# A change to a kernel

A Trainium2 kernel in raw Bass. Each change is traced through the code before it is run; then its result is given, and at the end why.

## The inputs

From the reference program:

~~~python
kernel_name = 'mk_xattn_seq_d1_seqx_r2_4d67ff'
_drawn_inputs = setup_inputs
def setup_inputs(seed: int=0):
    np.random.seed(seed)
    _w = jnp.asarray
    def _rec_inputs():
        import jax
        import jax.numpy as jnp
        _rk = jax.random.key(seed)
        x = -0.0002928 + 1 * jax.random.normal(jax.random.fold_in(_rk, 1), (8, 224, 512), jnp.float32)
        _lenS = 224 - jax.random.randint(jax.random.fold_in(_rk, 7), (8,), 0, max(1, 224 // 4) + 1, jnp.int32)
        _lenS2 = 750 - jax.random.randint(jax.random.fold_in(_rk, 8), (8,), 0, max(1, 750 // 4) + 1, jnp.int32)
        _ctx_1024P = jax.random.normal(jax.random.fold_in(_rk, 11), (8, 16, 512), jnp.float32)
        _ctx_1024c = jax.random.dirichlet(jax.random.fold_in(_rk, 511), 0.3 * jnp.ones((16,), jnp.float32), (8, 750))
        _ctx_1024t = jnp.einsum('bsk,bkd->bsd', _ctx_1024c, _ctx_1024P)
        _ctx_1024t = _ctx_1024t * jax.lax.rsqrt(jnp.mean(jnp.square(_ctx_1024t)) + 1e-12) * 0.953939
        ctx_1024 = -1.39393e-06 + 0.999914 * (_ctx_1024t + 0.3 * jax.random.normal(jax.random.fold_in(_rk, 611), (8, 750, 512), jnp.float32))
        return (x, ctx_1024)
    x, ctx_1024 = _rec_inputs()
    def _L0_xattn_setup():
        import jax, jax.numpy as jnp
        import numpy as np
        D_MODEL = 512
        HEADS = 16
        D_K = D_MODEL // HEADS
        key = jax.random.key(seed)
        ks = jax.random.split(key, 12)
        B, S = (2, 1024)
        s = 1.0 / np.sqrt(D_MODEL)
        return {'queries': jax.random.normal(ks[0], (B, S, D_MODEL), jnp.float32), 'keys': jax.random.normal(ks[1], (B, S, D_MODEL), jnp.float32), 'values': jax.random.normal(ks[2], (B, S, D_MODEL), jnp.float32), 'Wq': jax.random.normal(ks[3], (D_MODEL, D_MODEL), jnp.float32) * s, 'bq': jnp.zeros((D_MODEL,), jnp.float32), 'Wk': jax.random.normal(ks[4], (D_MODEL, D_MODEL), jnp.float32) * s, 'bk': jnp.zeros((D_MODEL,), jnp.float32), 'Wv': jax.random.normal(ks[5], (D_MODEL, D_MODEL), jnp.float32) * s, 'bv': jnp.zeros((D_MODEL,), jnp.float32), 'Wo': jax.random.normal(ks[6], (D_MODEL, D_MODEL), jnp.float32) * s, 'bo': jnp.zeros((D_MODEL,), jnp.float32), 'gamma': jnp.ones((D_MODEL,), jnp.float32), 'beta': jnp.zeros((D_MODEL,), jnp.float32)}
    _L0_xattn_all = _L0_xattn_setup()
    _L0_xattn_in = {k: v for k, v in _L0_xattn_all.items() if k in ('Wq', 'bq', 'Wk', 'bk', 'Wv', 'bv', 'Wo', 'bo', 'gamma', 'beta')}
    del _L0_xattn_all
    return {'x': x, 'ctx_1024': ctx_1024, 'L0_xattn_Wq': _L0_xattn_in['Wq'], 'L0_xattn_bq': _L0_xattn_in['bq'], 'L0_xattn_Wk': _L0_xattn_in['Wk'], 'L0_xattn_bk': _L0_xattn_in['bk'], 'L0_xattn_Wv': _L0_xattn_in['Wv'], 'L0_xattn_bv': _L0_xattn_in['bv'], 'L0_xattn_Wo': _L0_xattn_in['Wo'], 'L0_xattn_bo': _L0_xattn_in['bo'], 'L0_xattn_gamma': _L0_xattn_in['gamma'], 'L0_xattn_beta': _L0_xattn_in['beta']}
def setup_inputs(seed=0):
    import zlib
    import numpy as np
    out = dict(_drawn_inputs(seed))
    spreads = {'L0_xattn_bq': (0.0, 0.422),
     'L0_xattn_bk': (0.0, 0.8),
     'L0_xattn_bv': (0.0, 0.1),
     'L0_xattn_bo': (0.0, 0.1),
     'L0_xattn_gamma': (1.0, 0.2),
     'L0_xattn_beta': (0.0, 0.1)}
    factors = {}
    for name, (base, spread) in spreads.items():
        noise = np.random.default_rng([zlib.crc32(name.encode()), seed]).standard_normal(out[name].shape)
        drawn = base * np.exp(spread * noise) if base else spread * noise
        out[name] = jnp.asarray(drawn.astype(out[name].dtype))
    for name, factor in factors.items():
        out[name] = (out[name] * factor).astype(out[name].dtype)
    return out
~~~

## The kernel

This version passes the check below. Parts that the changes do not touch are left out, as marked.

~~~python
from contextlib import ExitStack
import concourse.bass as bass
from concourse import mybir
F32 = mybir.dt.float32
F16 = mybir.dt.float16
ALU = mybir.AluOpType
ACT = mybir.ActivationFunctionType
AX = mybir.AxisListType
WSCALE = 16.0
DMA = 16
def build(nc, x, ctx_tokens, Wq, bq, Wk, bk, Wv, bv, Wo, bo, gamma, beta, out):
    B, NQ, D = x.shape
    NK = ctx_tokens.shape[1]
    HEADS = 16
    DK = D // HEADS
    P = 128
    DT = D // P
    QP = NQ // 2
    KT = 6
    KP = NK // KT
    KH = NK // 2
    HG = P // DK
    UNITS = HEADS // HG
    UNIT = 2 * HG
    STEPS = UNIT * UNITS
    LAST = B - 1
    SCORE_SCALE = 1.0 / (WSCALE * WSCALE * float(DK) ** 0.5)
    SPLIT_ROWS = ((0, 0), (1, 0), (0, 1))
# ... lines 29 to 68 stand in the diff
        known = isinstance(b, int)
        found = dict(OWN) if not known or b < B else {}
        found.update(NEXT if not known or b < LAST else {})
        found.update(OUTPUT if not known or b > 0 else {})
        return found
    def is_last(u):
        return isinstance(u, int) and u == NU - 1
    def vector_sums(n):
        return isinstance(n, int) and n in VECTOR_HEADS
    def sums_on_gpsimd(n):
        return n - sum(i < n for i in VECTOR_HEADS) if isinstance(n, int) else n
    def has_next(b):
        return NEXT.items() <= tasks_of(b).items()
    def has_output(b):
        return OUTPUT.items() <= tasks_of(b).items()
    def iteration_tasks(b):
        found, splits = {}, 0
        for place, (s, t) in enumerate(sorted(tasks_of(b).items())):
            found[s] = (t, place, splits)
            splits += t[0] in SPLIT_KINDS
        return found
    def tasks_before(b):
        if isinstance(b, int):
            return PRO + sum(len(tasks_of(i)) for i in range(b))
        return PRO - len(OUTPUT) + (len(OWN) + len(NEXT) + len(OUTPUT)) * b
# ... lines 94 to 104 stand in the diff
        def psum(name, shape):
# ... lines 106 to 116 stand in the diff
        ctx_in = sb("ctx_in", [P, KT, D])
        x_in = sb("x_in", [P, 2, D])
        ctxT = sb("ctxT", [P, 2, DT, NK], F16)
        xT = sb("xT", [P, 2, DT, NQ], F16)
        KQ = NK + NQ
        Kc, Qc = slice(0, NK), slice(NK, KQ)
        parts = sb("parts", [P, UNITS, 2, KQ], F16)
        stacks = sb("stacks", [STACK_ROWS + HG, UNITS, HG, KQ], F16)
        v = [sb(f"v{p}", [P, KT, D]) for p in range(2)]
# ... lines 126 to 132 stand in the diff
        ones = sb("ones", [P, DK])
        recip = sb("recip", [P, NQ])
        attn_sums = sb("attn_sums", [P, 2, NQ])
        attn = sb("attn", [P, NQ])
# ... lines 137 to 142 left out
        rstd = sb("rstd", [P, 2])
        eps = sb("eps", [P, 1])
        minus_half = sb("minus_half", [P, 1])
        bias_rows = y[0:3 * DT, 0, 0:P]
# ... lines 147 to 153 stand in the diff
        stacked = [[sem(f"stacked{g}_{h}") for h in range(HG)] for g in range(UNITS)]
        stored = sem("stored")
        scores_ready, maxima_turned, scoresT_ready = sem("scores_ready"), sem("maxima_turned"), sem("scoresT_ready")
# ... lines 157 to 163 stand in the diff
        stats_ready, mean_ready, centered, bias_ready = sem("stats_ready"), sem("mean_ready"), sem("centered"), sem("bias_ready")
        ones_ready, ident_zero, ident_ready = sem("ones_ready"), sem("ident_zero"), sem("ident_ready")
        pick_zero, pick_ready = sem("pick_zero"), sem("pick_ready")
        pair_sums_ready, two_sums_ready, head_sums_ready = sem("pair_sums_ready"), sem("two_sums_ready"), sem("head_sums_ready")
        const_ready, resid_ready, var_eps_ready, rstd_ready = sem("const_ready"), sem("resid_ready"), sem("var_eps_ready"), sem("rstd_ready")
        y_scaled, y_ready = sem("y_scaled"), sem("y_ready")
        def need(eng, s, value):
            if not isinstance(value, int) or value > 0:
                eng.wait_ge(s, value)
# ... lines 173 to 181 left out
        def unit_before(b, g, back):
            u = UNITS * b + g - back
            return u if not isinstance(u, int) or 0 <= u < NU else None
        def due(stage, b, s):
            if isinstance(b, int) and b == B:
                return [(u, u % UNITS) for u in TAIL if TAIL[u].get(stage) == s]
            back, at = STAGES[stage]
            u = unit_before(b, s // UNIT, back)
            return [(u, (s // UNIT - back) % UNITS)] if s % UNIT == at and u is not None else []
        def head_and_tiles(u, piece):
            if is_last(u):
                return piece % HG, piece // HG
# ... lines 194 to 199 stand in the diff
        def split_views(t, bank, part):
            kind = t[0]
            if kind == "ctxT":
                i = t[1]
# ... lines 204 to 209 left out
            g = t[1]
            if kind == "K":
                return parts[:, g, part, KH * t[2]:KH * t[2] + KH], bank[:, 0:KH], bias16["k"][:, g:g + 1]
            return parts[:, g, 1 - part, Qc], bank[:, 0:NQ], bias16["q"][:, g:g + 1]
# ... lines 214 to 223 stand in the diff
                sp.dma_start(resid[0:QP], dram(x, b).rearrange("(q p) d -> p q d", p=QP)).then_inc(resid_loaded, DMA)
            def fill_stack(g):
                for h in range(HG):
                    rows_of_h = slice(DK * h, DK * h + DK)
                    for r, (q_part, k_part) in enumerate(SPLIT_ROWS):
                        to = slice(DK * r, DK * r + DK)
                        if q_part != k_part:
                            sp.dma_start(stacks[to, g, h, :], parts[rows_of_h, g, k_part, :]).then_inc(stacked[g][h], DMA)
                        else:
                            sp.dma_start(stacks[to, g, h, Kc], parts[rows_of_h, g, k_part, Kc]).then_inc(stacked[g][h], DMA)
                            sp.dma_start(stacks[to, g, h, Qc], parts[rows_of_h, g, 1 - q_part, Qc]).then_inc(stacked[g][h], DMA)
            def store(b, q):
                sp.dma_start(dram(out, b).rearrange("(q p) d -> p q d", p=QP)[:, q], y[0:QP, q]).then_inc(stored, DMA)
# ... lines 237 to 248 stand in the diff
            load_w("v", Wv)
# ... lines 250 to 257 stand in the diff
            fill_stack(1)
            load_resid(0)
            def iteration(b, parity):
                tasks = iteration_tasks(b)
# ... lines 262 to 294 stand in the diff
        def _(pe):
            def project_output(q, bank, tiles, batch):
                for k in tiles:
                    if k == 0:
                        pe.wait_ge(attn_low_saved, UNITS * batch + UNITS - 1)
                    if k == UNITS - 1:
                        pe.wait_ge(attn_low_saved, UNITS * batch + UNITS)
                    for a, c in ((0, 0), (0, 1), (1, 0)):
                        last = nc.tensor.matmul(bank[0:QP, :], attn_parts[:, a, k, QP * q:QP * q + QP], wT["o"][:, c, k, :],
                                                start=(k == 0 and (a, c) == (0, 0)), stop=(k == UNITS - 1 and (a, c) == (1, 0)))
                return last
# ... lines 306 to 315 stand in the diff
                    pe.wait_ge(x_loaded, DMA * (batch + 1))
                    for k in range(DT):
                        last = nc.tensor.transpose(bank[:, QP * k:QP * k + QP], x_in[0:QP, t[1], P * k:P * k + P], ident[0:QP, 0:QP])
                elif kind == "W":
                    pe.wait_ge(w_loaded[t[1]], DMA)
                    for f in range(DT):
                        last = nc.tensor.transpose(bank[:, P * f:P * f + P], w_in[:, "qkvo".index(t[1]), f, P * t[2]:P * t[2] + P], ident[:])
                elif kind == "O":
                    last = project_output(t[1], bank, range(UNITS), batch)
                else:
                    first, n_mm = True, 3 * DT
                    for k in range(DT):
                        for a, c in ((0, 0), (0, 1), (1, 0)):
                            if kind == "K":
                                g, half = t[1], t[2]
                                dst, lhsT, rhs = bank[:, 0:KH], wT["k"][:, a, k, P * g:P * g + P], ctxT[:, c, k, KH * half:KH * half + KH]
                            elif kind == "Q":
                                g = t[1]
                                dst, lhsT, rhs = bank[:, 0:NQ], wT["q"][:, a, k, P * g:P * g + P], xT[:, c, k, :]
                            else:
                                i = t[1]
                                dst, lhsT, rhs = bank[0:KP, :], ctxT[:, a, k, KP * i:KP * i + KP], wT["v"][:, c, k, :]
                            n_mm -= 1
                            last = nc.tensor.matmul(dst, lhsT, rhs, start=first, stop=(n_mm == 0))
                            first = False
                last.then_inc(task_ready, 1)
            def scores(s, batch):
# ... lines 343 to 357 stand in the diff
                                               ident[0:QP, 0:QP])
                last.then_inc(maxima_turned, 1)
            def scores_keymajor(u, g, piece):
                h, j = head_and_tiles(u, piece)
# ... lines 362 to 367 left out
                for i in range(2):
                    k = 2 * j + i
                    last = nc.tensor.matmul(ps_scoresT[0:KP, piece % 2, NQ * i:NQ * i + NQ],
                                            stacks[:, g, h, KP * k:KP * k + KP], stacks[:, g, h, Qc],
                                            start=True, stop=True)
                last.then_inc(scoresT_ready, 1)
# ... lines 374 to 381 stand in the diff
                    c = DK * h
                    last = nc.tensor.matmul(ps_attn[c:c + DK, 0:NQ], v[of_batch][0:KP, k, P * g + c:P * g + c + DK],
                                            probsT[0:KP, g % 2, h, k, :], start=(k == 0), stop=(k == KT - 1),
                                            tile_position=(0, c))
                last.then_inc(attn_ready, 1)
# ... lines 387 to 400 stand in the diff
                if isinstance(u, int):
                    need(pe, last_sums_ready, sum(n < HG * (u + 1) for n in VECTOR_HEADS))
                for h in range(HG):
                    c = DK * h
                    last = nc.tensor.matmul(ps_attn[c:c + DK, SUMS:SUMS + NQ], ones[0:KP, :], head_sums[0:KP, g % 2, h, :],
                                            start=True, stop=True, tile_position=(0, c))
# ... lines 407 to 424 stand in the diff
            def iteration(b, parity):
                tasks = iteration_tasks(b)
                before = tasks_before(b)
                for s in range(STEPS):
                    g = s // UNIT
                    if has_step(b, s + 1):
                        scores((s + 1) % STEPS, b if s < STEPS - 1 else b + 1)
                    u = unit_before(b, g, 1)
                    if u is not None:
                        if s % UNIT == 0:
# ... lines 435 to 440 stand in the diff
                    for u, g_u in due("sum_keys", b, s):
                        sum_keys(u, g_u)
                    if isinstance(b, int) and b == B:
                        for k in range(KT):
                            if s == 4 + k:
# ... lines 446 to 460 stand in the diff
            def high_part(t, n, bank):
                if t[0] not in SPLIT_KINDS:
                    return
                act.wait_ge(task_ready, n + 1)
                dst, src, b16 = split_views(t, bank, 0)
                if b16 is not None:
                    nc.scalar.activation(dst, src, ACT.Identity, bias=b16).then_inc(high_saved, 1)
                else:
                    nc.scalar.activation(dst, src, ACT.Copy, scale=WSCALE if t[0] == "W" else 1.0).then_inc(high_saved, 1)
            def save_maxima(u, g):
                act.wait_ge(maxima_turned, u + 1)
                nc.scalar.activation(stacks[STACK_ROWS:STACK_ROWS + HG, g, :, Qc],
                                     ps_scoresT[0:HG, 0:1, 0:NQ].broadcast_to([HG, HG, NQ]),
                                     ACT.Copy, scale=1.0 / MAX_SCALE).then_inc(maxima_saved, 1)
            def exp(u, g, piece):
# ... lines 476 to 479 left out
                    need(act, pair_sums_ready, HG * (u - 1))
                nc.scalar.activation(probsT[0:KP, g % 2, h, 2 * j:2 * j + 2, :].rearrange("p k q -> p (k q)"),
                                     ps_scoresT[0:KP, piece % 2, 0:2 * NQ], ACT.Exp, scale=SCORE_SCALE).then_inc(probs_ready, 1)
# ... lines 483 to 489 stand in the diff
                if task_n is not None:
                    act.wait_ge(task_ready, task_n)
                nc.scalar.activation(attn_parts[:, 0, g, :], attn[:], ACT.Identity,
                                     bias=bias16["v"][:, g:g + 1]).then_inc(attn_high_saved, 1)
# ... lines 494 to 496 left out
                high_part(t, n, pro_banks[n % PRO_BANKS])
            def iteration(b, parity):
                tasks = iteration_tasks(b)
                before = tasks_before(b)
                for s in range(STEPS):
# ... lines 502 to 508 stand in the diff
                    if u is not None:
                        if s % UNIT == 0:
                            save_maxima(u, (g - 1) % UNITS)
# ... lines 512 to 518 left out
        def _(dve):
            def save_task(t, n, splits, bank, batch, parity):
                kind = t[0]
                if kind in SPLIT_KINDS:
                    dst, src, b16 = split_views(t, bank, 1)
                    high = split_views(t, bank, 0)[0]
                    dve.wait_ge(high_saved, splits + 1)
                    if kind == "W":
                        nc.vector.scalar_tensor_tensor(dst, src, WSCALE, high, ALU.mult, ALU.subtract).then_inc(task_saved, 1)
                    elif b16 is not None:
                        nc.vector.scalar_tensor_tensor(dst, src, b16, high, ALU.add, ALU.subtract).then_inc(task_saved, 1)
                    else:
                        nc.vector.tensor_tensor(dst, src, high, ALU.subtract).then_inc(task_saved, 1)
                elif kind == "V":
                    dve.wait_ge(task_ready, n + 1)
                    nc.vector.tensor_copy(v[parity][0:KP, t[1]], bank[0:KP, :]).then_inc(task_saved, 1)
                else:
                    q = t[1]
                    dve.wait_ge(task_ready, n + 1)
                    if q == 0:
                        dve.wait_ge(resid_ready, 2 * (batch + 1))
                    nc.vector.scalar_tensor_tensor(y[0:QP, q], bank[0:QP, :], 1.0 / (WSCALE * WSCALE), resid[0:QP, q],
                                                   ALU.mult, ALU.add).then_inc(task_saved, 1)
                    dve.wait_ge(task_saved, n + 1)
                    nc.vector.bn_stats(stats[0:QP, q], y[0:QP, q]).then_inc(stats_ready, 1)
            def mean_of(q):
                nc.vector.bn_aggr(mean_var[0:QP, q], stats[0:QP, q]).then_inc(mean_ready, 1)
            def center(q, batch):
                dve.wait_ge(rstd_ready, 2 * batch + q + 1)
                nc.vector.tensor_scalar(y[0:QP, q], y[0:QP, q], mean_var[0:QP, q, 0:1], rstd[0:QP, q:q + 1],
                                        ALU.subtract, ALU.mult).then_inc(centered, 1)
            def gamma_beta(q, batch):
                dve.wait_ge(centered, 2 * batch + q + 1)
# ... lines 552 to 567 stand in the diff
                dve.wait_ge(attn_copied, u + 1)
                nc.vector.reciprocal(recip[:, cols], attn_sums[:, 1, cols]).then_inc(recip_ready, 1)
            def scale_attn(u):
# ... lines 571 to 574 left out
            def sum_head(u, g, h):
                dve.wait_ge(probs_ready, PIECES * u + 3 * h + 3)
                nc.vector.tensor_reduce(head_sums[0:KP, g % 2, h, :], probsT[0:KP, g % 2, h].rearrange("p k q -> p q k"),
                                        AX.X, ALU.add).then_inc(last_sums_ready, 1)
# ... lines 579 to 582 left out
            nc.vector.memset(top[:], 0.0).then_inc(top_zero, 1)
            splits = 0
            for n, t in enumerate(prologue):
# ... lines 586 to 598 stand in the diff
                for s in range(STEPS):
                    T = STEPS * b + s
                    g = s // UNIT
# ... lines 602 to 615 stand in the diff
                            sum_head(u, (g - back) % UNITS, h)
                    for half in range(2):
                        for u, _ in due(("invert", half), b, s):
# ... lines 619 to 623 left out
                    last = isinstance(b, int) and b == B
                    wait_for_rstd = 4 if last else 3
# ... lines 626 to 632 left out
        def _(pool):
# ... lines 634 to 643 left out
            for g in range(UNITS):
                k_rows = stacks[STACK_ROWS:STACK_ROWS + HG, g, :, Kc]
                last = nc.gpsimd.affine_select(out=k_rows, in_=k_rows, compare_op=ALU.not_equal, fill=-MAX_SCALE,
# ... lines 647 to 714 left out
~~~

## The check

Each version is built for the chip and then run in the instruction-level simulator with its race detector on. The run must end, and the outputs must be finite and agree with the reference within bounds. A version can fail by a data race, a semaphore race, a deadlock, NaN or inf, wrong values, a read of memory that it has not written, or a refusal by the build. The simulator fills memory that was never written with NaN and refuses most reads of bytes that still belong to an earlier tile.

## Change 1, to the kernel above

~~~diff
--- before.py
+++ after.py
@@ -29,40 +29,40 @@
     STACK_ROWS = DK * len(SPLIT_ROWS)
     STACK_DMAS = 4
     CTX_PARTS = (slice(0, 112), slice(112, KP))
-    HALVES = 2 * STEPS
-    RING = 3
-    BANK = [i % RING for i in range(HALVES)]
-    BANK[-1] = 1
+    BANK_COLS = 512
+    RING = 2
     PIECES = 3 * HG
     WARM_UP = 8
     MAX_SCALE = 1024.0
     NU = B * UNITS
     VECTOR_HEADS = (HG * (NU - 1) - 2, HG * (NU - 1) - 1)
     assert QP * 2 == NQ and KP * KT == NK and UNITS % 2 == 0 and STACK_ROWS + HG <= P and KT == 6
-    OWN = {0: ("K", 2, 0), 1: ("V", 0), 2: ("K", 2, 1), 3: ("Q", 2), 4: ("K", 3, 0), 5: ("V", 1), 8: ("K", 3, 1),
-           9: ("V", 2), 11: ("V", 3), 12: ("Q", 3), 14: ("V", 4), 17: ("V", 5)}
-    NEXT = {6: ("ctxT", 0), 10: ("ctxT", 1), 13: ("ctxT", 2), 15: ("K", 0, 0), 16: ("K", 1, 0), 18: ("ctxT", 3),
-            19: ("ctxT", 4), 20: ("xT", 0), 21: ("ctxT", 5), 22: ("xT", 1), 23: ("K", 0, 1), 25: ("Q", 0),
-            27: ("K", 1, 1), 29: ("Q", 1)}
-    OUTPUT = {24: ("O", 0), 26: ("O", 1)}
-    assert all(len(t) % 2 == 0 for t in (OWN, NEXT, OUTPUT))
+    VISIT = 1
+    OWN = {0: ("K", 2, 1), 3: ("K", 3, 1), 4: ("Q", 2), 5: ("V", 3), 7: ("V", 4), 8: ("Q", 3), 11: ("V", 5)}
+    NEXT = {2: ("ctxT", 0), 6: ("ctxT", 1), 10: ("ctxT", 2), 12: ("xT", 0), 13: ("K", 0, 0), 14: ("ctxT", 3), 15: ("V", 0),
+            16: ("ctxT", 4), 19: ("K", 1, 0), 20: ("ctxT", 5), 22: ("V", 1), 23: ("xT", 1), 24: ("K", 0, 1), 26: ("Q", 0),
+            27: ("V", 2), 28: ("Q", 1), 29: ("K", 1, 1), 30: ("K", 2, 0), 31: ("K", 3, 0)}
+    OUTPUT = {18: ("O", 0), 21: ("O", 1)}
+    TASK_BANKS = 2
+    VISIT_BANK = VISIT % TASK_BANKS
+    EARLY_V = [t[1] for t in NEXT.values() if t[0] == "V"]
+    assert OWN.keys() | NEXT.keys() | OUTPUT.keys() == {s for s in range(STEPS) if s % UNIT != VISIT} and UNIT % TASK_BANKS == 0
     assert not OWN.keys() & NEXT.keys() and not (OWN.keys() | NEXT.keys()) & OUTPUT.keys()
     O_STEPS = sorted(OUTPUT)
-    STAGES = {**{("attend", k): (2, 2 + k) for k in range(KT)}, "sum_keys": (2, 7), "copy": (3, 0), ("invert", 0): (3, 1),
-              ("invert", 1): (3, 2), "scale": (3, 3), "high": (3, 4), "low": (3, 5)}
-    TAIL = {NU - 3: {"copy": 0, ("invert", 0): 1, ("invert", 1): 2, "scale": 3, "high": 4, "low": 5},
-            NU - 2: {**{("attend", k): max(k, 1) for k in range(KT)}, "sum_keys": 5, "copy": 6, ("invert", 0): 7, ("invert", 1): 8,
+    STAGES = {**{("attend", k): (2, VISIT) for k in range(KT)}, "sum_keys": (2, VISIT), "copy": (2, 2), ("invert", 0): (2, 3),
+              ("invert", 1): (2, 4), "scale": (2, 5), "high": (2, 6), "low": (2, 7)}
+    TAIL = {NU - 2: {**{("attend", k): max(k, 1) for k in range(KT)}, "sum_keys": 5, "copy": 6, ("invert", 0): 7, ("invert", 1): 8,
                      "scale": 9, "high": 10, "low": 10},
             NU - 1: {"copy": 11, ("invert", 0): 12, ("invert", 1): 13, "scale": 14, "high": 15, "low": 16}}
     HIGH_STEP, LOW_STEP = STAGES["high"][1], STAGES["low"][1]
     SUM_STEPS = ((1, 4, 0), (1, 5, 1), (1, 7, 2), (2, 0, 3))
-    assert 2 * UNIT + LOW_STEP < O_STEPS[0] and O_STEPS[1] < 3 * UNIT + HIGH_STEP
+    assert UNIT + LOW_STEP < O_STEPS[0] and O_STEPS[1] < 2 * UNIT + HIGH_STEP
     STEP_OF = {t: s for s, t in {**OWN, **NEXT, **OUTPUT}.items()}
     SPLIT_KINDS = ("ctxT", "xT", "K", "Q", "W")
     prologue = ([("xT", 0), ("xT", 1)] + [("ctxT", i) for i in range(3)] + [("W", "k", k) for k in range(DT)]
                 + [("ctxT", i) for i in range(3, KT)] + [("K", 0, 0), ("W", "q", 0), ("W", "q", 1), ("K", 0, 1),
                    ("W", "q", 2), ("W", "q", 3), ("K", 1, 0), ("Q", 0), ("W", "v", 0), ("W", "v", 1), ("W", "v", 2), ("W", "v", 3),
-                   ("K", 1, 1), ("W", "o", 0), ("W", "o", 1), ("W", "o", 2), ("W", "o", 3), ("Q", 1)])
+                   ("K", 1, 1), ("W", "o", 0), ("W", "o", 1), ("W", "o", 2), ("W", "o", 3), ("Q", 1), ("K", 2, 0), ("V", 0), ("K", 3, 0), ("V", 1), ("V", 2)])
     PRO = len(prologue)
     PRO_BIASES = prologue.index(("K", 0, 0))
     def tasks_of(b):
@@ -94,11 +94,18 @@
     def splits_before(b):
         return len([t for t in prologue if t[0] in SPLIT_KINDS]) + len([t for t in {**OWN, **NEXT}.values() if t[0] in SPLIT_KINDS]) * b
     def inputs_of(t):
-        if t not in NEXT.values() or t[0] not in "KQ":
+        if t not in NEXT.values() or t[0] not in "KQV":
             return []
+        if t[0] == "V":
+            return [("ctxT", t[1])]
         return [("xT", 0), ("xT", 1)] if t[0] == "Q" else [("ctxT", i) for i in range(3 * t[2], 3 * t[2] + 3)]
     def batch_of(t, s, b):
         return b - 1 if s in OUTPUT else b + 1 if s in NEXT else b
+    def saved_by(b, step):
+        found = sorted(tasks_of(b))
+        if step < 0:
+            return tasks_before(b) - (step == -2 and not (isinstance(b, int) and b == 0))
+        return tasks_before(b) + sum(s <= step for s in found)
     with ExitStack() as stack:
         def sb(name, shape, dt=F32):
             return stack.enter_context(nc.sbuf_tensor(name, shape, dt))
@@ -106,11 +113,12 @@
             return stack.enter_context(nc.psum_tensor(name, shape, F32))
         def sem(name):
             return stack.enter_context(nc.semaphore(name))
-        ps_scores = psum("ps_scores", [P, RING, 512])
+        ps_scores = psum("ps_scores", [P, RING, 2 * BANK_COLS])
         ps_scoresT = psum("ps_scoresT", [P, 2, 512])
-        ps_attn = psum("ps_attn", [P, 512])
-        ps_task = psum("ps_task", [P, 2, 512])
-        pro_banks = [ps_scores[:, i] for i in range(RING)] + [ps_task[:, i] for i in range(2)]
+        ps_task = psum("ps_task", [P, TASK_BANKS, BANK_COLS])
+        ps_attn = ps_task[:, VISIT_BANK]
+        score_banks = [ps_scores[:, i, c:c + BANK_COLS] for i in range(RING) for c in (0, BANK_COLS)]
+        pro_banks = score_banks + [ps_task[:, i] for i in range(TASK_BANKS)]
         PRO_BANKS = len(pro_banks)
         SUMS = 256
         wT = {w: sb(f"w{w}T", [P, 2, DT, D], F16) for w in "qkvo"}
@@ -126,7 +134,6 @@
         probsT = sb("probsT", [P, 2, HG, KT, NQ])
         w_in = probsT[:].rearrange("p u h k q -> p (u h k q)")[:, 0:4 * DT * D].rearrange(
             "p (w t d) -> p w t d", w=4, t=DT)
-        top_halves = sb("top_halves", [P, 2, 2, HG, 2])
         top = sb("top", [P, 2, HG + P])
         pair_sums = sb("pair_sums", [P, 3, NQ])
         head_sums = sb("head_sums", [P, 2, HG, NQ])
@@ -147,7 +154,7 @@
         bias16 = {w: sb(f"b{w}16", [P, DT]) for w in "qkv"}
         rows = {n: sb(f"{n}_row", [P, D]) for n in ("gamma", "beta", "bo")}
         ident = sb("ident", [P, P])
-        ctx_half_loaded, ctx_loaded, x_loaded = sem("ctx_half_loaded"), sem("ctx_loaded"), sem("x_loaded")
+        ctx_loaded, x_loaded = [sem(f"ctx_loaded{i}") for i in range(2)], sem("x_loaded")
         w_loaded = {w: sem(f"w{w}_loaded") for w in "qkvo"}
         bias_loaded, rows_loaded, bias_turned = sem("bias_loaded"), sem("rows_loaded"), sem("bias_turned")
         resid_loaded = sem("resid_loaded")
@@ -157,7 +164,7 @@
         task_ready, attn_ready, sums_ready = sem("task_ready"), sem("attn_ready"), sem("sums_ready")
         maxima_saved, probs_ready, attn_copied = sem("maxima_saved"), sem("probs_ready"), sem("attn_copied")
         high_saved, attn_high_saved = sem("high_saved"), sem("attn_high_saved")
-        half_top_ready, top_ready, task_saved = sem("half_top_ready"), sem("top_ready"), sem("task_saved")
+        top_ready, task_saved = sem("top_ready"), sem("task_saved")
         top_zero = sem("top_zero")
         recip_ready, attn_scaled, attn_low_saved = sem("recip_ready"), sem("attn_scaled"), sem("attn_low_saved")
         last_sums_ready, last_scaled, last_ready = sem("last_sums_ready"), sem("last_scaled"), sem("last_ready")
@@ -194,6 +201,16 @@
             return piece // 3, piece % 3
         def has_step(b, s):
             return not isinstance(b, int) or 0 <= STEPS * b + s < STEPS * B
+        def task_bank(b, s):
+            return ps_task[:, O_STEPS.index(s) if isinstance(b, int) and b == B else s % TASK_BANKS]
+        def visit_before(b, s):
+            if isinstance(b, int) and b == B:
+                return NU - 2
+            at = s - TASK_BANKS
+            tasks = tasks_of(b)
+            while at >= 0 and at not in tasks and at % UNIT != VISIT:
+                at -= TASK_BANKS
+            return unit_before(b, at // UNIT, 2) if at >= 0 and at % UNIT == VISIT else None
         def pieces_of(s):
             i = s % UNIT
             return (2 * i - 4, 2 * i - 3) if i >= 2 else ()
@@ -214,10 +231,11 @@
         block = stack.enter_context(nc.Block())
         @block.sync
         def _(sp):
-            def load_ctx(b):
+            def load_ctx(b, half):
                 tokens = dram(ctx_tokens, b).rearrange("(k p) d -> p k d", p=KP)
+                tiles = slice(KT // 2 * half, KT // 2 * half + KT // 2)
                 for part in CTX_PARTS:
-                    sp.dma_start(ctx_in[part], tokens[part]).then_inc(ctx_loaded, DMA)
+                    sp.dma_start(ctx_in[part, tiles], tokens[part, tiles]).then_inc(ctx_loaded[half], DMA)
             def load_x(b):
                 sp.dma_start(x_in[0:QP], dram(x, b).rearrange("(q p) d -> p q d", p=QP)).then_inc(x_loaded, DMA)
             def load_resid(b):
@@ -237,12 +255,9 @@
             def load_w(w, W):
                 sp.dma_start(w_in[:, "qkvo".index(w)], W.rearrange("(t p) d -> p t d", p=P)).then_inc(w_loaded[w], DMA)
             load_x(0)
-            first = ctx_tokens[0].rearrange("(k p) d -> p k d", p=KP)
-            for part in CTX_PARTS:
-                sp.dma_start(ctx_in[part, 0:KT // 2], first[part, 0:KT // 2]).then_inc(ctx_half_loaded, DMA)
+            load_ctx(0, 0)
             load_w("k", Wk)
-            for part in CTX_PARTS:
-                sp.dma_start(ctx_in[part, KT // 2:KT], first[part, KT // 2:KT]).then_inc(ctx_loaded, DMA)
+            load_ctx(0, 1)
             for i, v in enumerate((bk, bq, bv)):
                 sp.dma_start(bias_rows[DT * i:DT * i + DT], v.rearrange("(t p) -> t p", p=P)).then_inc(bias_loaded, DMA)
             load_w("q", Wq)
@@ -250,8 +265,9 @@
             load_w("o", Wo)
             sp.wait_ge(task_saved, prologue.index(("Q", 0)) + 1)
             fill_stack(0)
+            for half in range(2):
+                load_ctx(1, half)
             load_x(1)
-            load_ctx(1)
             for name, v in (("gamma", gamma), ("beta", beta), ("bo", bo)):
                 sp.dma_start(rows[name][0:QP], v.partition_broadcast(QP)).then_inc(rows_loaded, DMA)
             sp.wait_ge(task_saved, prologue.index(("Q", 1)) + 1)
@@ -262,33 +278,38 @@
                 before = tasks_before(b)
                 def after(*kinds):
                     return before + max(tasks[STEP_OF[t]][1] for t in kinds) + 1
+                def load_ctx_half(half):
+                    sp.wait_ge(task_ready, after(*[("ctxT", KT // 2 * half + i) for i in range(KT // 2)]))
+                    load_ctx(b + 2, half)
+                def store_half(q):
+                    if q == 1 and isinstance(b, int) and b == B:
+                        sp.wait_ge(last_ready, 1)
+                    else:
+                        sp.wait_ge(y_ready, 2 * (b - 1) + q + 1)
+                    store(b - 1, q)
+                more_loads = has_next(b) and not (isinstance(b, int) and b == LAST - 1)
                 if 0 in tasks:
-                    def fill(g):
-                        sp.wait_ge(task_saved, after(("K", g, 0), ("K", g, 1), ("Q", g)))
+                    for g in (2, 3):
+                        sp.wait_ge(task_saved, after(("K", g, 1), ("Q", g)))
                         fill_stack(g)
-                    fill(2)
-                    fill(3)
+                if more_loads:
+                    for half in range(2):
+                        load_ctx_half(half)
+                    sp.wait_ge(task_ready, after(("xT", 0), ("xT", 1)))
+                    load_x(b + 2)
+                if has_output(b):
+                    store_half(0)
                 if has_next(b):
-                    if not (isinstance(b, int) and b == LAST - 1):
-                        sp.wait_ge(task_ready, after(*[("ctxT", i) for i in range(KT)]))
-                        load_ctx(b + 2)
-                        sp.wait_ge(task_ready, after(("xT", 0), ("xT", 1)))
-                        load_x(b + 2)
                     sp.wait_ge(task_saved, after(("K", 0, 0), ("K", 0, 1), ("Q", 0)))
                     fill_stack(0)
                 if has_output(b):
-                    for q in range(2):
-                        if q == 1 and isinstance(b, int) and b == B:
-                            sp.wait_ge(last_ready, 1)
-                        else:
-                            sp.wait_ge(y_ready, 2 * (b - 1) + q + 1)
-                        store(b - 1, q)
-                    if has_step(b, 0):
-                        sp.wait_ge(stored, 2 * DMA * b)
-                        load_resid(b)
+                    store_half(1)
                 if has_next(b):
                     sp.wait_ge(task_saved, after(("K", 1, 0), ("K", 1, 1), ("Q", 1)))
                     fill_stack(1)
+                if has_output(b) and has_step(b, 0):
+                    sp.wait_ge(stored, 2 * DMA * b)
+                    load_resid(b)
             batches(sp, iteration)
             sp.wait_ge(stored, DMA * 2 * B)
         @block.tensor
@@ -306,10 +327,7 @@
             def task(t, n, bank, batch):
                 kind = t[0]
                 if kind == "ctxT":
-                    if isinstance(batch, int) and batch == 0 and t[1] < KT // 2:
-                        pe.wait_ge(ctx_half_loaded, DMA * len(CTX_PARTS))
-                    else:
-                        pe.wait_ge(ctx_loaded, DMA * len(CTX_PARTS) * (batch + 1))
+                    pe.wait_ge(ctx_loaded[t[1] // (KT // 2)], DMA * len(CTX_PARTS) * (batch + 1))
                     for k in range(DT):
                         last = nc.tensor.transpose(bank[:, KP * k:KP * k + KP], ctx_in[0:KP, t[1], P * k:P * k + P], ident[0:KP, 0:KP])
                 elif kind == "xT":
@@ -343,15 +361,13 @@
                 g, h, q = s // UNIT, s % UNIT // 2, s % 2
                 if q == 0:
                     pe.wait_ge(stacked[g][h], DMA * STACK_DMAS * (batch + 1))
-                for c in range(2):
-                    i = 2 * s + c
-                    before = max(j for j in range(-HALVES, i) if BANK[j % HALVES] == BANK[i])
-                    need(pe, half_top_ready, HALVES * batch + before + 1)
-                    nc.tensor.matmul(ps_scores[0:QP, BANK[i], 0:KH],
-                                     stacks[0:STACK_ROWS, g, h, NK + QP * q:NK + QP * q + QP],
-                                     stacks[0:STACK_ROWS, g, h, KH * c:KH * c + KH], start=True, stop=True).then_inc(scores_ready, 1)
+                need(pe, top_ready, STEPS * batch + s - RING + 1)
+                for keys in (slice(0, BANK_COLS), slice(BANK_COLS, NK)):
+                    last = nc.tensor.matmul(ps_scores[0:QP, s % RING, keys], stacks[0:STACK_ROWS, g, h, NK + QP * q:NK + QP * q + QP],
+                                            stacks[0:STACK_ROWS, g, h, keys], start=True, stop=True)
+                last.then_inc(scores_ready, 1)
             def turn_maxima(u, g):
-                pe.wait_ge(top_ready, u + 1)
+                pe.wait_ge(top_ready, UNIT * (u + 1))
                 need(pe, probs_ready, PIECES * u - 1)
                 for q in range(2):
                     last = nc.tensor.transpose(ps_scoresT[:, 0, QP * q:QP * q + QP], top[0:QP, g % 2, HG * q:HG * q + P],
@@ -374,8 +390,7 @@
             def attend(u, g, k, batch, of_batch):
                 if k == 0:
                     pe.wait_ge(probs_ready, PIECES * (u + 1))
-                    need(pe, attn_copied, u)
-                if g == 0:
+                if g == 0 and k not in EARLY_V:
                     place = next(place for t, place, _ in iteration_tasks(batch).values() if t == ("V", k))
                     pe.wait_ge(task_saved, tasks_before(batch) + place + 1)
                 for h in range(HG):
@@ -387,14 +402,14 @@
             def attend_last(k):
                 u, g = NU - 1, UNITS - 1
                 pe.wait_ge(probs_ready, PIECES * u + HG * (k // 2 + 1))
-                for bank, signal in ((1, attn_ready), (2, sums_ready)):
+                for bank, signal in ((0, attn_ready), (1, sums_ready)):
                     for h in range(HG):
                         c = DK * h
-                        last = nc.tensor.matmul(ps_scores[c:c + DK, bank, 0:NQ],
-                                                v[LAST % 2][0:KP, k, P * g + c:P * g + c + DK] if bank == 1 else ones[0:KP, :],
+                        last = nc.tensor.matmul(ps_scores[c:c + DK, 0, BANK_COLS * bank:BANK_COLS * bank + NQ],
+                                                v[LAST % 2][0:KP, k, P * g + c:P * g + c + DK] if bank == 0 else ones[0:KP, :],
                                                 probsT[0:KP, g % 2, h, k, :], start=(k == 0), stop=(k == KT - 1),
                                                 tile_position=(0, c))
-                    if bank == 1 or k == KT - 1:
+                    if bank == 0 or k == KT - 1:
                         last.then_inc(signal, 1)
             def sum_keys(u, g):
                 pe.wait_ge(head_sums_ready, sums_on_gpsimd(HG * (u + 1)))
@@ -407,18 +422,18 @@
                 last.then_inc(sums_ready, 1)
             pe.wait_ge(ident_ready, 1)
             for _ in range(WARM_UP):
-                nc.tensor.matmul(ps_attn[:, 0:P], ident[:], ident[:], start=True, stop=True)
+                nc.tensor.matmul(ps_scoresT[:, 0, 0:P], ident[:], ident[:], start=True, stop=True)
             for n, t in enumerate(prologue):
                 if n >= PRO_BANKS:
                     pe.wait_ge(task_saved, n - PRO_BANKS + 1)
                 if n == PRO_BIASES:
                     pe.wait_ge(bias_loaded, 3 * DMA)
-                    nc.tensor.transpose(ps_attn[:, 0:3 * DT], bias_rows[:], ident[0:3 * DT, 0:3 * DT]).then_inc(bias_turned, 1)
+                    nc.tensor.transpose(ps_scoresT[:, 0, 0:3 * DT], bias_rows[:], ident[0:3 * DT, 0:3 * DT]).then_inc(bias_turned, 1)
                 if t[0] in "KQ":
                     own = [("xT", 1)] if t[0] == "Q" else [("ctxT", 3 * t[2] + 2)]
                     pe.wait_ge(task_saved, max(prologue.index(i) for i in own + [("W", t[0].lower(), DT - 1)]) + 1)
                 task(t, n, pro_banks[n % PRO_BANKS], 0)
-            pe.wait_ge(task_saved, max(n for n in range(PRO) if n % PRO_BANKS < RING) + 1)
+            pe.wait_ge(task_saved, max(n for n in range(PRO) if n % PRO_BANKS < len(score_banks)) + 1)
             pe.wait_ge(pick_ready, 1)
             pe.wait_ge(ones_ready, 1)
             scores(0, 0)
@@ -435,6 +450,8 @@
                             turn_maxima(u, (g - 1) % UNITS)
                         for piece in pieces_of(s):
                             scores_keymajor(u, (g - 1) % UNITS, piece)
+                    if due(("attend", 0), b, s) and not (isinstance(b, int) and b == B):
+                        need(pe, task_saved, saved_by(b, s - TASK_BANKS))
                     for k in range(KT):
                         for u, g_u in due(("attend", k), b, s):
                             attend(u, g_u, k, b if g >= 2 else b - 1, parity if g >= 2 else 1 - parity)
@@ -446,15 +463,19 @@
                                 attend_last(k)
                     if s in tasks:
                         t, place, _ = tasks[s]
-                        pe.wait_ge(task_saved, before + max([place - 1] + [tasks[STEP_OF[i]][1] + 1 for i in inputs_of(t)]))
+                        pe.wait_ge(task_saved, max([saved_by(b, s - TASK_BANKS)] + [before + tasks[STEP_OF[i]][1] + 1 for i in inputs_of(t)]))
+                        visited = visit_before(b, s)
+                        if visited is not None:
+                            pe.wait_ge(attn_copied, visited + 1)
                         if isinstance(b, int) and b == B:
-                            project_output(t[1], ps_task[:, place % 2], [UNITS - 1], b - 1).then_inc(task_ready, 1)
+                            project_output(t[1], task_bank(b, s), [UNITS - 1], b - 1).then_inc(task_ready, 1)
                         else:
-                            task(t, before + place, ps_task[:, place % 2], batch_of(t, s, b))
+                            task(t, before + place, task_bank(b, s), batch_of(t, s, b))
                     if isinstance(b, int) and b == B and s == 2 * UNIT - 1:
                         pe.wait_ge(task_saved, before)
-                        for t, place, _ in tasks.values():
-                            project_output(t[1], ps_task[:, place % 2], range(UNITS - 1), b - 1)
+                        pe.wait_ge(attn_copied, NU - 1)
+                        for at, (t, _, _) in tasks.items():
+                            project_output(t[1], task_bank(b, at), range(UNITS - 1), b - 1)
             batches(pe, iteration)
         @block.scalar
         def _(act):
@@ -483,7 +504,7 @@
             def copy_attn(u):
                 act.wait_ge(sums_ready, u + 1)
                 need(act, attn_scaled, u)
-                source = ps_attn[:].rearrange("p (a q) -> p a q", a=2) if not is_last(u) else ps_scores[:, 1:3]
+                source = (ps_attn if not is_last(u) else ps_scores[:, 0]).rearrange("p (a q) -> p a q", a=2)
                 nc.scalar.copy(attn_sums[:], source[:, :, 0:NQ]).then_inc(attn_copied, 1)
             def attn_high(u, g, task_n):
                 act.wait_ge(attn_scaled, u + 1)
@@ -502,7 +523,7 @@
                     g = s // UNIT
                     if s - 1 in tasks:
                         t, place, _ = tasks[s - 1]
-                        high_part(t, before + place, ps_task[:, place % 2])
+                        high_part(t, before + place, task_bank(b, s - 1))
                     for u, _ in due("copy", b, s):
                         copy_attn(u)
                     u = unit_before(b, g, 1)
@@ -552,16 +573,12 @@
                 nc.vector.tensor_tensor(y[0:QP, q], y[0:QP, q], rows["gamma"][0:QP], ALU.mult).then_inc(last_scaled, 1)
                 dve.wait_ge(last_scaled, 1)
                 nc.vector.tensor_tensor(y[0:QP, q], y[0:QP, q], rows["beta"][0:QP], ALU.add).then_inc(last_ready, 1)
-            def row_max(s, T):
+            def row_max(s, T, unit):
                 g, h, q = s // UNIT, s % UNIT // 2, s % 2
-                for c in range(2):
-                    dve.wait_ge(scores_ready, 2 * T + c + 1)
-                    nc.vector.tensor_reduce(top_halves[0:QP, g % 2, q, h, c:c + 1], ps_scores[0:QP, BANK[2 * s + c], 0:KH],
-                                            AX.X, ALU.max).then_inc(half_top_ready, 1)
-            def unit_top(g, unit):
-                dve.wait_ge(half_top_ready, 2 * UNIT * (unit + 1))
-                need(dve, maxima_turned, unit - 1)
-                nc.vector.tensor_reduce(top[0:QP, g % 2, 0:2 * HG].rearrange("p (q h) -> p q h", q=2), top_halves[0:QP, g % 2],
+                if s % UNIT == 0:
+                    need(dve, maxima_turned, unit - 1)
+                dve.wait_ge(scores_ready, T + 1)
+                nc.vector.tensor_reduce(top[0:QP, g % 2, HG * q + h:HG * q + h + 1], ps_scores[0:QP, s % RING, 0:NK],
                                         AX.X, ALU.max).then_inc(top_ready, 1)
             def invert_sums(u, half):
                 cols = slice(QP * half, QP * half + QP)
@@ -586,13 +603,13 @@
                 if n == PRO_BIASES:
                     dve.wait_ge(bias_turned, 1)
                     for i, w in enumerate("kqv"):
-                        nc.vector.tensor_scalar(bias16[w][:], ps_attn[:, DT * i:DT * i + DT], WSCALE, None,
+                        nc.vector.tensor_scalar(bias16[w][:], ps_scoresT[:, 0, DT * i:DT * i + DT], WSCALE, None,
                                                 ALU.mult).then_inc(bias_ready, 1)
                     dve.wait_ge(bias_ready, 3)
                 save_task(t, n, splits, pro_banks[n % PRO_BANKS], 0, 0)
                 splits += t[0] in SPLIT_KINDS
             dve.wait_ge(top_zero, 1)
-            row_max(0, 0)
+            row_max(0, 0, 0)
             def iteration(b, parity):
                 tasks = iteration_tasks(b)
                 before = tasks_before(b)
@@ -602,14 +619,13 @@
                     if has_output(b) and s - 2 in O_STEPS:
                         dve.wait_ge(stats_ready, 2 * (b - 1) + O_STEPS.index(s - 2) + 1)
                     if has_step(b, s + 1):
-                        row_max((s + 1) % STEPS, T + 1)
+                        row_max((s + 1) % STEPS, T + 1, UNITS * b + (s + 1) // UNIT)
                     if has_output(b) and s - 2 in O_STEPS:
                         mean_of(O_STEPS.index(s - 2))
-                    if s % UNIT == UNIT - 1 and has_step(b, s):
-                        unit_top(g, UNITS * b + g)
                     if s - 1 in tasks:
                         t, place, splits = tasks[s - 1]
-                        save_task(t, before + place, splits_before(b) + splits, ps_task[:, place % 2], batch_of(t, s - 1, b), parity)
+                        save_task(t, before + place, splits_before(b) + splits, task_bank(b, s - 1), batch_of(t, s - 1, b),
+                                  1 - parity if s - 1 in NEXT else parity)
                     for back, i, h in SUM_STEPS:
                         u = unit_before(b, g, back)
                         if u is not None and s % UNIT == i and vector_sums(HG * u + h):
~~~

### Trace

1. Hunks in order.
- Constants: `RING = 2`, banks of 512 columns, `VISIT = 1`, new OWN/NEXT/OUTPUT, STAGES and TAIL; the prologue gains K(2,0), V0, K(3,0), V1, V2.
- `inputs_of` gains V; `saved_by` is new.
- PSUM: `ps_scores` [P,2,1024], `ps_task` [P,2,512], and `ps_attn` becomes `ps_task[:, 1]`.
- `top_halves` goes; `ctx_loaded` is split by half; `half_top_ready` goes.
- `task_bank` and `visit_before` are new.
- SP: half loads of ctx; stores and fills reordered.
- PE: `scores` waits `top_ready`; `attend` loses its `attn_copied` wait; tasks and visits wait `saved_by`; the tail moves to `ps_scores[:, 0]`; bias turn and warm-up move to `ps_scoresT`.
- ACT: `copy_attn` source and `task_bank`.
- DVE: one `row_max` per step, `unit_top` removed, `save_task` with the changed V parity.

2. PSUM space. Per partition, 2·4096 + 2·2048 + 2·2048 = 16384 bytes, exactly eight banks. Score matmuls cover columns 0:512 and 512:750, each inside one bank. The space closes.

3. Score ring. `need(pe, top_ready, STEPS * batch + s - RING + 1)`: at s=2, T=2 it waits for 1, so the row max of T=0 has read slot 0. At T=0 and T=1 the need is at most 0. The prologue wait on the last score-bank task covers the first use. `top[g % 2]` is rewritten after `maxima_turned >= unit - 1`. Closes.

4. ctxT is a single buffer. ctxT3 at 14 follows K(3,1) at 3 and V3 at 5; ctxT4 at 16 follows V4 at 7; ctxT5 at 20 follows V5 at 11. ctxT0 at 2 follows V0, K(2,0) and K(3,0) of the previous iteration on PE. `act.wait_ge(task_ready, n + 1)` carries PE's order to the writer; the Trainium skill says matmuls complete in program order. Closes.

5. `parts` of units 2 and 3 are rewritten at steps 30 and 31. Are the fill DMAs still reading? PE waited on `stacked[2][h]` at steps 15 to 21 and on `stacked[3][3]` at step 29, each for 16·4·(batch+1), before tasks 30 and 31. Closes. Early V at step 15 writes `v[1 - parity]` after visits 1 and 9 have finished with the previous batch. Closes.

6. Shared bank 1. Task 3 waits `attn_copied` for visit 1, task 11 for visit 9, task 19 for visit 17 and task 27 for visit 25. In LAST, task 21 walks past absent 19 to visit 17. In the tail no task lies between visit 25 and the visit for NU-2, but the latter waits `probs_ready` for all of NU-2, and ACT, a strict FIFO per the Trainium skill's ScalarE queue text, issued that copy at step 26 before the last exps. Closes.

7. Counts. OWN has 7 tasks, NEXT 19, OUTPUT 2: 28 per full iteration. The prologue has 35 (30 + 5). Iteration 0 has 26 tasks, so `tasks_before(1)` = 61. The formula gives 35 − 2 + 28 = 61. Splits: OWN has K(2,1), K(3,1), Q2, Q3 = 4; NEXT has 8 transposes, 6 K, 2 Q = 16; total 20. These agree.

8. Who drains each task? ACT has `for s in range(STEPS)` and `if s - 1 in tasks: ... high_part(...)`. DVE has `if s - 1 in tasks: ... save_task(...)`. With STEPS = 32, s − 1 runs from −1 to 30. NEXT now holds `31: ("K", 3, 0)`. Is step 31 drained at s=0 of the next iteration? There s − 1 = −1, and `iteration_tasks` takes its keys from `sorted(tasks_of(b).items())`, whose keys come only from the three dicts. −1 is never a key. Before the change the largest key was 29, drained at s=30, so the old loop needed no carry-over.

9. Could another printed line drain it? The DVE hunk between the row max and `SUM_STEPS` has only the `s - 1` save. The ACT hunk has only the `s - 1` high part at the top of the step. The lines left out in both loops are unchanged from a version with no task at 31, and lie beside the invert, scale, exp and attention stages; they are not printed. The printed code has no save for step 31.

10. Run of the boundary 0 to 1. PE issues K(3,0) at step 31 of b=0, raising `task_ready` to 61. ACT's last high part is for K(2,0) at 30; DVE's last save is the same. `task_saved` stands at 60 and `high_saved` one below `splits_before(1)`. At b=1, s=0, PE waits `saved_by(1, -2)` = 61 − 1 = 60, which passes, and K(2,1) is issued; `task_ready` is 62.

11. b=1, s=1. u = 4·1 + 0 − 2 = 2, so a visit is due: `need(pe, task_saved, saved_by(b, s - TASK_BANKS))` = `saved_by(1, -1)` = 61. Can the save of K(2,1) supply it? ACT at s=1 waits `task_ready >= 62`, met, and raises `high_saved` to `splits_before(1)`. DVE at s=1 runs `dve.wait_ge(high_saved, splits + 1)` with splits = `splits_before(1)`, so it needs one more. The next ACT high part belongs to ctxT0 at step 2 and waits `task_ready >= 63`, which PE raises only after the visit. PE waits for DVE, DVE for ACT, ACT for PE: a closed cycle. SP's fills also wait on `task_saved` and cannot help.

12. Second suspicion: `max([saved_by(...)] + [before + ...])` compares values that may be register expressions where `b` is not an int; formerly `max` saw ints only. The lines of `batches` are left out, and how an expression compares is not shown. A build refusal is possible but cannot be established. If `b` is an int this is harmless.

13. Half loads: `ctx_loaded[half]` receives two DMAs per batch and each wait is for 32·(batch+1). The next batch's load follows the `task_ready` of that half's transposes, so no increments of two batches mix. Closes.

14. Weighing. The step-31 task is issued by PE but never drained by the printed ACT and DVE loops, and the first visit of iteration 1 needs its save. That stop is certain on every schedule unless an unprinted line drains it. Before it nothing printed races. The expression comparison is the rival, a refusal at build. The forecast is a deadlock early in the second batch.

Verdict before the run: it deadlocks (chance of passing: 8 in 100).

### Result

The version was refused by the build.

~~~text
ValueError: Cannot take boolean of RuntimeValue at compile time! Try & or | instead
  line 315, in build: @block.tensor
  line 479, in _: batches(pe, iteration)
  line 185, in batches: iteration(2 * pair + 1, 1)
  line 466, in iteration: pe.wait_ge(task_saved, max([saved_by(b, s - TASK_BANKS)] + [before + tasks[STEP_OF[i]][1] + 1 for i in inputs_of(t)]))
~~~

## Trying a fix

Step 12 found it: line 466's `max` compares `saved_by(...)` with `before + ...`, which line 185's `2 * pair + 1` makes RuntimeValues. Compare integer offsets, then add `before`. Steps 8 to 11 found a second stop, the undrained step-31 task; a `-1` entry drains it.

~~~diff
--- before.py
+++ after.py
@@ -87,4 +87,6 @@
             found[s] = (t, place, splits)
             splits += t[0] in SPLIT_KINDS
+        if has_output(b) and 0 in found:
+            found[-1] = (NEXT[STEPS - 1], -1, -1)
         return found
     def tasks_before(b):
@@ -102,9 +104,10 @@
     def batch_of(t, s, b):
         return b - 1 if s in OUTPUT else b + 1 if s in NEXT else b
+    def saved_in(b, step):
+        if step < 0:
+            return -1 if step == -2 and not (isinstance(b, int) and b == 0) else 0
+        return sum(s <= step for s in tasks_of(b))
     def saved_by(b, step):
-        found = sorted(tasks_of(b))
-        if step < 0:
-            return tasks_before(b) - (step == -2 and not (isinstance(b, int) and b == 0))
-        return tasks_before(b) + sum(s <= step for s in found)
+        return tasks_before(b) + saved_in(b, step)
     with ExitStack() as stack:
         def sb(name, shape, dt=F32):
@@ -464,5 +467,5 @@
                     if s in tasks:
                         t, place, _ = tasks[s]
-                        pe.wait_ge(task_saved, max([saved_by(b, s - TASK_BANKS)] + [before + tasks[STEP_OF[i]][1] + 1 for i in inputs_of(t)]))
+                        pe.wait_ge(task_saved, before + max([saved_in(b, s - TASK_BANKS)] + [tasks[STEP_OF[i]][1] + 1 for i in inputs_of(t)]))
                         visited = visit_before(b, s)
                         if visited is not None:
~~~

Every argument of `max` is now an int. At s=0 of a batch after the first, ACT and DVE find key -1 and drain task `before - 1`, split `splits_before(b) - 1`, from bank 1, ahead of the visit at s=1; the output-only iteration gets no such key. The risks are a left-out line that scans `tasks`, and a race or wait in the new schedule that the build refusal hid. Chance of passing: 66 in 100.

The patched version passed the check.

The run confirms that the fully patched version builds and passes; it was not run on a chip. The patch cures the refusal and gives up no overlap and no part of the change: the waits keep their thresholds. No run tested the `found[-1]` entry alone, so the deadlock it is meant to prevent is traced, not shown. The visit's wait needs no mending, since `need` compares only ints.

## Why change 1 failed

The deciding rule comes from the message: an expression whose value is known only at run time cannot decide a Python comparison while the kernel is built. The replaced line kept `before` outside `max([place - 1] + ...)`, so only ints were compared.

The second rule comes from the printed loops: each task that PE issues needs its DVE save before a wait counts on it, and a task of the split kinds, such as K, needs its ACT part before that save. Before the change the largest key was 29, which `s - 1` reached inside the same iteration.

On a chip. The build refuses this version, so no program exists and nothing reaches a chip.

The trace in hindsight. Step 12 reached the right line but left it as "A build refusal is possible but cannot be established", and step 14 ranked a deadlock above it. The printed code gave stronger signs. `need` tests `not isinstance(value, int) or value > 0`, which keeps a non-int away from a comparison. `tasks_before` has a separate return for a non-int `b`. The replaced line kept the base outside `max`. A refusal while the kernel is built also comes before any run, so it had to rank first.

Steps 8 to 11 describe a second fault. Key 31 is not matched by `if s - 1 in tasks`, and the visit at step 1 of the next iteration waits for 61 saves with 60 made. Those counts hold on recount. The deadlock itself was not run, because the build refused first.

To carry over. When a change moves a loop-dependent base inside `max`, or any other Python comparison, check whether the loop index can be a runtime value. Compare only plain ints and add the base outside; a refusal found there ranks ahead of any deadlock in the same version.
